# A change to a kernel

A Trainium2 kernel in raw Bass. Each change is traced through the code before it is run; then its result is given, and at the end why.

## The inputs

From the reference program:

~~~python
kernel_name = 'mk_gnn_ffn_d4_gnn_r32_9fc779'
~~~

The reference program's inputs, by name, type and shape:

~~~text
x: float32 [3125, 256]
src: int32 [50000]
dst: int32 [50000]
L0_gnn_W: float32 [4, 64, 256]
L0_gnn_attn: float32 [4, 128]
L0_ffn_gate_w: float32 [256, 8]
L0_ffn_gate_b: float32 [8]
L0_ffn_w1: float32 [8, 256, 1024]
L0_ffn_b1: float32 [8, 1024]
L0_ffn_w2: float32 [8, 1024, 256]
L0_ffn_b2: float32 [8, 256]
L1_gnn_W1: float32 [256, 256]
L1_gnn_b1: float32 [256]
L1_gnn_W2: float32 [256, 256]
L1_gnn_b2: float32 [256]
L1_gnn_wa1: float32 [256]
L1_gnn_ba1: float32 [1]
L1_gnn_wa2: float32 [256]
L1_gnn_ba2: float32 [1]
L1_ffn_Wg: float32 [8, 256]
L1_ffn_bg: float32 [8]
L1_ffn_W1: float32 [8, 1024, 256]
L1_ffn_b1: float32 [8, 1024]
L1_ffn_W2: float32 [8, 256, 1024]
L1_ffn_b2: float32 [8, 256]
L2_gnn_W: float32 [256, 256]
L2_gnn_b: float32 [256]
L2_ffn_gamma: float32 [256]
L2_ffn_beta: float32 [256]
L2_ffn_Wr: float32 [256, 8]
L2_ffn_br: float32 [8]
L2_ffn_W1: float32 [8, 256, 512]
L2_ffn_b1: float32 [8, 512]
L2_ffn_W2: float32 [8, 512, 256]
L2_ffn_b2: float32 [8, 256]
L3_gnn_w1: float32 [256, 256]
L3_gnn_b1: float32 [256]
L3_gnn_gamma: float32 [256]
L3_gnn_beta: float32 [256]
L3_gnn_w2: float32 [256, 256]
L3_gnn_b2: float32 [256]
L3_gnn_w_gcn: float32 [256, 256]
L3_gnn_b_gcn: float32 [256]
L3_ffn_Wg: float32 [256, 8]
L3_ffn_bg: float32 [8]
L3_ffn_W1: float32 [8, 256, 512]
L3_ffn_b1: float32 [8, 512]
L3_ffn_W2: float32 [8, 512, 256]
L3_ffn_b2: float32 [8, 256]
~~~

## The kernel

This version passes the check below. Parts that the changes do not touch are left out, as marked.

~~~python
from contextlib import ExitStack
import concourse.bass as bass
import concourse.mybir as mybir
ALU = mybir.AluOpType
ACT = mybir.ActivationFunctionType
AX = mybir.AxisListType.X
F32 = mybir.dt.float32
I32 = mybir.dt.int32
N = 3125
P = 128
T = -(-N // P)
NP = T * P
LAST = N - (T - 1) * P
U = 5
G = T // U
D = 256
# ... lines 17 to 19 left out
HD = D // HEADS
EXPERTS = 8
SLOTS = 128
# ... lines 23 to 36 left out
    def sb(self, name, shape, dt=F32):
        return self.ctx.enter_context(self.nc.sbuf_tensor(f"{self.name}_{name}", shape, dt))
    def ps(self, name, shape=(128, 512)):
        return self.ctx.enter_context(self.nc.psum_tensor(f"{self.name}_{name}", list(shape), F32))
    def sem(self, name):
        s = self.nc.alloc_semaphore(f"{self.name}_{name}")
        self.sems.append(s)
        return s
# ... lines 45 to 49 left out
def turns(eng, body, last=G):
    body(0)
    with eng.Fori(1, last - 1) as g:
        body(g)
    body(last - 1)
def ago(g, k, n):
    return (g, k - n) if k >= n else (g - 1, k - n + U)
def bcast(row, parts):
    return bass.AP(tensor=row.tensor, offset=row.offset, ap=[[0, parts]] + [list(x) for x in row.ap])
class Kernel:
    def __init__(self, nc, inp, out):
# ... lines 61 to 72 left out
        def sb(name, shape, dt=F32):
            return self.ctx.enter_context(nc.sbuf_tensor(name, shape, dt))
# ... lines 75 to 88 left out
        self.a2 = sb("a2", [P, T])
# ... lines 90 to 96 left out
def constants(K):
    nc = K.nc
    with Phase(nc, "const") as ph:
        dumped = ph.sb("dumped", [SLOTS, 2, D])
        made, written = ph.sem("made"), ph.sem("written")
        with nc.Block() as block:
            @block.sync
            def _(e):
                e.dma_start(K.xres[0:N, :].rearrange("n d -> (n d)").rearrange("(a b) -> a b", a=P), K.inp["x"].rearrange("n d -> (n d)").rearrange("(a b) -> a b", a=P)).then_inc(written, 16)
                e.wait_ge(made, 1)
                e.dma_start(K.xres[N:NP, :], dumped[0:NP - N, 0, :]).then_inc(written, 16)
                e.dma_start(K.xres[NP:NP + SLOTS, :], dumped[:, 1, :]).then_inc(written, 16)
                e.wait_ge(written, 48)
            @block.gpsimd
            def _(e):
                approx = dict(allow_small_or_imprecise_dtypes=True)
                e.memset(dumped[:], 0.0).then_inc(made, 1)
                e.memset(K.ident[:], 0.0).then_inc(made, 1)
                e.memset(K.upto[:], 1.0).then_inc(made, 1)
                e.memset(K.ones[:], 1.0)
                e.memset(K.real[:], 1.0).then_inc(made, 1)
                e.wait_ge(made, 4)
# ... lines 119 to 131 left out
        self.eng, self.sem, self.n = eng, sem, 0
# ... lines 133 to 137 left out
def node_stats(e, link, x, st, mean, rstd, sq, diff, power, x_in=None, each=16):
# ... lines 139 to 145 left out
    link(e.tensor_tensor(diff[:], me, mo, ALU.subtract))
# ... lines 147 to 155 left out
def inverse_root(e, link, x, root, tmp, power):
    asked, given, n = power
    e.sem_inc(asked, 1)
# ... lines 159 to 161 left out
    link(e.tensor_tensor(tmp[:], root[:], root[:], ALU.mult))
    link.settle()
    link(e.tensor_tensor(tmp[:], tmp[:], x[:], ALU.mult))
    link.settle()
    link(e.tensor_scalar(tmp[:], tmp[:], -0.5, 1.5, ALU.mult, ALU.add))
    link.settle()
    link(e.tensor_tensor(x[:], tmp[:], root[:], ALU.mult))
# ... lines 169 to 176 left out
def project(K, layer, w, M, bias, finish_steps):
    nc = K.nc
    with Phase(nc, f"proj{layer}") as ph:
        F = finish_steps(K, ph)
        x = ph.sb("x", [P, T, D])
        if "tile" in F:
            y, y_turn = ph.sb("y", [P, T, D]), ph.sb("y_turn", [P, U, M])
# ... lines 184 to 195 left out
        xn_made, turned, xT_made, y_sum, y_made, step = (ph.sem(n) for n in ("xn_made", "turned", "xT_made", "y_sum", "y_made", "step"))
        finished, row_turned, row_made, stored, tile_done = (ph.sem(n) for n in ("finished", "row_turned", "row_made", "stored", "tile_done"))
        base = {}
        power = (ph.sem("var_ready"), ph.sem("rstd_ready"), 1)
        with nc.Block() as block:
            @block.sync
            def _(e):
# ... lines 203 to 208 left out
                for dst, src in F.get("loads", []):
# ... lines 210 to 212 left out
                if "tile" in F:
                    for g in range(G):
                        e.wait_ge(tile_done, F["tile_steps"] * U * (g + 1))
                        of = slice(g * U, (g + 1) * U)
                        for dst, src in F["stores"](x, y):
# ... lines 218 to 220 left out
                if "tile" not in F:
                    for dst, src in F["stores"](x, y):
                        e.dma_start(dst, src).then_inc(stored, 16)
                        k += 1
                if F.get("rows"):
                    e.wait_ge(row_made, 1)
                    for dst, src in F["row_stores"]:
# ... lines 228 to 230 left out
            base["w"] = 16 * (1 + (bias is not None) + len(F.get("loads", [])))
            @block.tensor
            def _(e):
                e.wait_ge(w_in, base["w"])
                def product(g, k):
                    t, s = g * U + k, SLOT[k]
                    e.wait_ge(xT_made, t + 1)
                    if not (isinstance(t, int) and t < 3):
                        e.wait_ge(y_made, t - BACK[k] + 1)
# ... lines 240 to 242 left out
                def body(g):
                    for k in range(U):
                        t, s = g * U + k, SLOT[k]
                        e.wait_ge(xn_made, t + 1)
                        if not (isinstance(t, int) and t < 3):
                            e.wait_ge(xT_made, t - BACK[k] + 1)
                        for h in range(H):
                            ins = e.transpose(xT_ps[s][:, h * P:(h + 1) * P], xn[:, k, h * 128:(h + 1) * 128], K.ident[0:P, 0:P])
                        ins.then_inc(turned, 1)
                        if not (isinstance(t, int) and t < 1):
                            product(*ago(g, k, 1))
                turns(e, body)
                product(G - 1, U - 1)
                if F.get("rows"):
                    src, cols = F["rows"]
                    e.wait_ge(finished, 1)
                    e.transpose(row_ps[0][0:cols, 0:P], src, K.ident[0:P, 0:P]).then_inc(row_turned, 1)
            @block.scalar
            def _(e):
                root_of(e, power, sq, rstd)
                def body(g):
                    for k in range(U):
                        t = g * U + k
                        s = SLOT[k]
                        e.wait_ge(turned, t + 1)
# ... lines 268 to 274 stand in the diff
                node_stats(e, link, x, st, mean, rstd, sq, diff, power, x_in)
                e.wait_ge(w_in, base["w"])
                def normalise(g, k):
                    t = g * U + k
                    if not (isinstance(t, int) and t < U):
                        e.wait_ge(turned, t - U + 1)
                        if added is not None:
                            e.wait_ge(added, t - U + 1)
                    e.tensor_scalar(xn[:, k, :], x[:, bass.ds(t, 1), :].rearrange("p a d -> p (a d)"), mean[:, bass.ds(t, 1)], rstd[:, bass.ds(t, 1)],
                                    ALU.subtract, ALU.mult).then_inc(xn_made, 1)
                def collect(g, k):
                    t = g * U + k
                    e.wait_ge(y_sum, t + 1)
# ... lines 288 to 293 stand in the diff
                        e.tensor_tensor(o, y_ps[SLOT[k]][0:P, 0:M], bsb[:], ALU.add).then_inc(y_made, 1)
                    if F.get("add_xn"):
# ... lines 296 to 313 stand in the diff
                if "tile" in F:
                    e.wait_ge(tile_done, F["tile_steps"] * T)
                else:
                    F["finish"](e, link, y)
                    link.settle()
                e.sem_inc(finished, 1)
                if F.get("rows"):
                    src, cols = F["rows"]
                    e.wait_ge(row_turned, 1)
                    e.tensor_copy(F["rows_sb"][0:cols, :], row_ps[0][0:cols, 0:P]).then_inc(row_made, 1)
def project_attention(K):
    def steps(K, ph):
        tmp = ph.sb("tmp", [P, T, D])
        feat = ph.sb("feat", [P, T, HEADS * (HD + 1)])
        att = ph.sb("att", [P, 2, HD])
        rows = ph.sb("rows", [HEADS * T, P])
        def finish(e, link, y):
            for i, into in enumerate((K.a_src, K.b_dst)):
                for h in range(HEADS):
                    link(e.tensor_tensor(tmp[:, :, h * HD:(h + 1) * HD], y[:, :, h * HD:(h + 1) * HD],
                                         att[:, i:i + 1, :].broadcast_to([P, T, HD]), ALU.mult))
                link.settle()
                for h in range(HEADS):
                    link(e.tensor_reduce(into[:, h, :], tmp[:, :, h * HD:(h + 1) * HD], AX, ALU.add))
# ... lines 338 to 350 left out
ROWS = 100
# ... lines 352 to 357 left out
UROW = 4
def edge_ranges(K):
    nc = K.nc
    FP16 = mybir.dt.float16
    with Phase(nc, "rng") as ph:
        raw = ph.sb("raw", [ROWS, 2, 4 * EP], I32)
        val = ph.sb("val", [ROWS, 2, 4 * EP])
        low, high = ph.sb("low", [ROWS, UROW]), ph.sb("high", [ROWS, UROW])
# ... lines 366 to 385 left out
        loaded, made, valued, turned, step, ended, turned2, edged, turned3 = (
            ph.sem(n) for n in ("loaded", "made", "valued", "turned", "step", "ended", "turned2", "edged", "turned3"))
        with nc.Block() as block:
            @block.sync
            def _(e):
                for i, n in enumerate(("src", "dst")):
                    e.dma_start(raw[:, i, :], K.inp[n].rearrange("(a x) -> a x", a=ROWS)).then_inc(loaded, 16)
                e.wait_ge(rowed, 1)
                e.dma_start(K.dst_row, val16[:]).then_inc(row_stored, 16)
                e.wait_ge(row_stored, 16)
            @block.gpsimd
            def _(e):
                approx = dict(allow_small_or_imprecise_dtypes=True)
                e.iota(number[:, 0, :], pattern=[[1, UROW]], base=1, channel_multiplier=UROW, **approx).then_inc(made, 1)
                e.iota(number[:, 1, :], pattern=[[-1, UROW]], base=ETILES, channel_multiplier=-UROW, **approx).then_inc(made, 1)
                e.iota(win_low[:], pattern=[[DW, NWIN]], base=0, channel_multiplier=0, **approx).then_inc(made, 1)
            @block.tensor
            def _(e):
                e.wait_ge(valued, 2)
                for i in range(2):
                    for b in range(4):
                        ins = e.transpose(tp[i][0:EP, b * ROWS:(b + 1) * ROWS], val[:, i, b * EP:(b + 1) * EP], K.ident[0:ROWS, 0:ROWS])
                    ins.then_inc(turned, 1)
                e.wait_ge(windowed, 1)
                for i in range(2):
                    e.transpose(wl[0:1, i * ROWS:(i + 1) * ROWS], win[:, i:i + 1], K.ident[0:ROWS, 0:ROWS]).then_inc(turned4, 1)
                e.wait_ge(ended, 1)
                for i in range(2):
                    e.transpose(er[i][0:NWIN, 0:ROWS], ends[:, i, :], K.ident[0:ROWS, 0:ROWS]).then_inc(turned2, 1)
                e.wait_ge(edged, 1)
                for i in range(2):
                    e.transpose(fl[0:1, i * NWIN:(i + 1) * NWIN], edge[:, i:i + 1], K.ident[0:NWIN, 0:NWIN]).then_inc(turned3, 1)
            @block.vector
            def _(e):
# ... lines 420 to 427 left out
                e.wait_ge(made, 3)
                tiles = val[:, 1, :].rearrange("a (m x) -> a m x", m=UROW)
                link(e.tensor_reduce(low[:], tiles, AX, ALU.min))
# ... lines 431 to 433 left out
                link(e.tensor_reduce(win[:, 0:1], low[:], AX, ALU.min))
# ... lines 435 to 439 left out
                e.sem_inc(windowed, 1)
                for m in range(UROW):
                    link(e.tensor_scalar(m1[:, m, :], win_low[:], float(DW), low[:, m:m + 1], ALU.add, ALU.is_gt))
# ... lines 443 to 450 left out
                e.sem_inc(ended, 1)
# ... lines 452 to 472 left out
                do(e.scalar_tensor_tensor(out=many_w, in0=wl[0:1, ROWS:2 * ROWS], scalar=1.0, in1=first_w, op0=ALU.add, op1=ALU.subtract))
                do(e.tensor_tensor_scan(before_w, one[:], many_w, 0.0, ALU.mult, ALU.add))
                do(e.tensor_tensor(before_w, before_w, many_w, ALU.subtract))
# ... lines 476 to 494 left out
                e.sem_inc(edged, 1)
# ... lines 496 to 510 left out
def count_edges(K):
    nc = K.nc
    NB = 7
    BF16, FP16 = mybir.dt.bfloat16, mybir.dt.float16
    RING = 2
    widths = [min(4, T - 4 * b) for b in range(NB)]
    with Phase(nc, "cnt") as ph:
# ... lines 518 to 536 left out
        root, tmp = ph.sb("root", [P, T]), ph.sb("tmp", [P, T])
# ... lines 538 to 542 left out
        numbered, seen, passed, step, ready, zeroed, row_turned, asked, given = (
            ph.sem(n) for n in ("numbered", "seen", "passed", "step", "ready", "zeroed", "row_turned", "asked", "given"))
# ... lines 545 to 561 left out
        with nc.Block() as block:
            @block.gpsimd
            def _(e):
                approx = dict(allow_small_or_imprecise_dtypes=True)
                e.memset(blank[:], 0.0).then_inc(blank_made, 1)
                e.iota(lanes[:], pattern=[[1, P]], base=0, channel_multiplier=0, **approx).then_inc(numbered, 1)
                e.iota(cells[:].rearrange("p (h t d) -> p h t d", h=2, t=T), pattern=[[DW * DW // 2, 2], [1, T], [DW, DW // 2]], base=0, channel_multiplier=0, **approx).then_inc(numbered, 1)
                e.iota(offset[:], pattern=[[DW * DW, NWIN]], base=0, channel_multiplier=0, **approx).then_inc(numbered, 1)
            @block.sync
            def _(e):
# ... lines 572 to 576 left out
                def keep_counts(g, k):
                    j = g * U + k
                    e.wait_ge(copied, NB * (j + 1))
                    e.sem_inc(seen, 1)
                    e.dma_start(K.adjT[bass.ds(j * P, P), :], cnt_sb[:, SLOT[k], :]).then_inc(kept[k], 16)
                def body(g):
                    for k in range(U):
                        j = g * U + k
                        e.wait_ge(stripped, 2 * WPT * (j + 1))
                        e.sem_inc(seen, 1)
                        e.dma_start(adj3[:, :, bass.ds(j * P, P)], strip[:, SLOT[k], :, :]).then_inc(laid[k], 16)
                        if late(j, 1):
                            keep_counts(*ago(g, k, 1))
# ... lines 590 to 596 left out
            def _(e):
                e.sem_inc(used, RING)
# ... lines 599 to 641 left out
            def _(e):
                e.wait_ge(zeroed, 2)
                def mark(g, k):
# ... lines 645 to 648 left out
                    e.activation(gone[:], cnt_sb[:, SLOT[k], :], ACT.Relu, bias=far[:], scale=-FAR).then_inc(gone_made, 1)
# ... lines 650 to 664 left out
                def body(g):
                    for k in range(U):
                        j = g * U + k
                        strip_free(g, k)
                        for i in range(WPT):
                            e.wait_ge(counted, WPT * j + i + 1)
                            for h in range(2):
                                c0 = i * DW + h * DW // 2
                                e.copy(strip[:, SLOT[k], :, c0:c0 + DW // 2], acc[i % 2][h][:, 0:HALF].rearrange("p (t d) -> p t d", t=T)).then_inc(stripped, 1)
# ... lines 674 to 687 left out
            def _(e):
# ... lines 689 to 692 left out
                def maximum(g, k, h):
                    j = g * U + k
                    if h == 0:
# ... lines 696 to 698 left out
                        e.sem_inc(passed, 1)
                    if h >= 2 or late(j, 1):
                        e.wait_ge(top_made, HEADS * j + h - 1)
                        e.sem_inc(passed, 1)
# ... lines 703 to 707 left out
                def body(g):
                    for k in range(U):
                        j = g * U + k
                        for i in range(WPT):
# ... lines 712 to 717 left out
                            def unit(t, p):
                                e.wait_ge(used, p + 1)
                                into = bass.ds(p % RING, 1)
# ... lines 721 to 756 left out
def aggregate(K, layer, passes, matrix, M, feat_cols, weigh=None, scale=None):
# ... lines 758 to 760 left out
    WMAX = 13 * P
    with Phase(nc, f"agg{layer}") as ph:
        block_sb = ph.sb("block", [P, U, WMAX])
# ... lines 764 to 771 left out
        if attention:
            low = ph.sb("low", [P, 3, 2, WMAX])
# ... lines 774 to 776 left out
            part = ph.sb("part", [P, 13, 2, HD])
# ... lines 778 to 780 left out
        sums = ph.sb("sums", [M, 2, WMAX])
# ... lines 782 to 802 left out
        with nc.Block() as block:
# ... lines 804 to 824 left out
                    def body(g):
                        for k in range(U):
                            t = g * U + k
                            i = q * T + t
                            if not (isinstance(i, int) and i < U):
                                e.wait_ge(used, i - U + 1)
                            e.dma_start(block_sb[:, k, 0:sum(chunks)], matrix[bass.ds(t * P, P), first * P:first * P + sum(chunks)]).then_inc(block_in[k], 16)
                            e.dma_start(feat[:, k, :], K.feat[bass.ds(t * P, P), fc:fc + 2 * M]).then_inc(block_in[k], 16)
# ... lines 833 to 906 left out
                def body(g):
                    for k in range(U):
                        block_of(q * T + g * U + k, g, k)
                        if q > 0 and k == 0 and isinstance(g, int) and g == 0:
                            evacuate(q - 1)
# ... lines 912 to 915 left out
            def _(e):
# ... lines 917 to 926 left out
                for q in range(len(passes)):
# ... lines 928 to 953 left out
                    if weigh:
                        e.wait_ge(exp_made, 2 * NW * T * (q + 1) if attention else T * (q + 1))
                        e.sem_inc(rows_used, 1)
            @block.vector
            def _(e):
# ... lines 959 to 961 left out
                def evacuate(q):
# ... lines 963 to 967 left out
                    for c, w in enumerate(chunks):
                        e.tensor_copy(sums[:, 1, c0:c0 + w], ps[4 + c][0:M, 0:w]).then_inc(copied, 1)
# ... lines 970 to 972 left out
                    if attention:
# ... lines 974 to 986 left out
                        e.tensor_tensor(x[:, q % 2, 0:count, :], x[:, q % 2, 0:count, :], part[:, 0:count, :, :].rearrange("p j i f -> p j (i f)"), ALU.add).then_inc(x_made, 1)
# ... lines 988 to 993 left out
                for q in range(len(passes)):
                    n = geometry(q)[1] * P
                    def weigh_block(i, g, k):
                        s = SLOT[k]
                        if attention:
                            for a in range(2):
                                e.wait_ge(exp_made, 2 * (NW * i + a) + 2)
                                e.tensor_tensor(wgt[:, s, a, 0:n], wgt[:, s, a, 0:n], low[:, s, a, 0:n], ALU.max).then_inc(max_made, 1)
# ... lines 1002 to 1010 left out
                    def split_features(i, g, k):
# ... lines 1012 to 1018 left out
                        e.tensor_tensor(lower[:, s, :], feat[:, k, :], top12[:, s, :], ALU.subtract).then_inc(split, 1)
# ... lines 1020 to 1025 left out
DENSE = 3
DENSE_TURNS = (T + 1) // 2
def edge_attention(K):
# ... lines 1029 to 1032 left out
    HF = HD + 1
    with Phase(nc, "att") as ph:
# ... lines 1035 to 1053 left out
        block_sb = ph.sb("block", [P, 2, DN])
# ... lines 1055 to 1058 left out
        numbered, tabled, zeroed, x_in, stored, tick, passed = (ph.sem(n) for n in ("numbered", "tabled", "zeroed", "x_in", "stored", "tick", "passed"))
# ... lines 1060 to 1062 left out
        hotT_made, hotT_used, summed, scored, exp_made, msg_made = (
            ph.sem(n) for n in ("hotT_made", "hotT_used", "summed", "scored", "exp_made", "msg_made"))
        hot_made, hot_used, agged, evicted, all_in, step, closing, x_made = (
            ph.sem(n) for n in ("hot_made", "hot_used", "agged", "evicted", "all_in", "step", "closing", "x_made"))
        spread, shifted, lowered, ones_made, dense_in = (ph.sem(n) for n in ("spread", "shifted", "lowered", "ones_made", "dense_in"))
# ... lines 1068 to 1102 left out
        with nc.Block() as block:
            @block.sync
            def _(e):
# ... lines 1106 to 1115 left out
                def body(r, dense, final):
                    if final:
                        return
                    for k in range(4):
                        c = 4 * r + k
                        e.wait_ge(gathered[k], 16 * CH * (r + 1))
                        e.sem_inc(tick, 1)
                        load_index(r + 1, k)
                        e.wait_ge(summed, c + 1)
                        e.sem_inc(tick, 1)
                        load_rows(r + 1, k)
# ... lines 1127 to 1132 left out
            def _(e):
                approx = dict(allow_small_or_imprecise_dtypes=True)
                e.iota(mine[:], pattern=[[P, T]], base=-SHIFT, channel_multiplier=1, **approx).then_inc(numbered, 1)
                e.iota(nodes[:], pattern=[[1, NP]], base=-SHIFT, channel_multiplier=0, **approx).then_inc(numbered, 1)
                e.memset(z_sb[:], 1.0).then_inc(ones_made, 1)
                first_g = first_group(e)
                def body(r, dense, final):
                    for k in range(4):
                        c = 4 * r + k
                        e.wait_ge(index_in[k], 16 * (r + 1))
                        if late(c, 4):
                            e.wait_ge(msg_made, c)
                        e.sem_inc(tick, 1)
                        for i in range(CH):
                            e.indirect_dma_start(got[:, k, i, :], None, K.feat, bass.IndirectOffsetOnAxis(ap=index[:, k, i:i + 1], axis=0)).then_inc(gathered[k], 16)
                groups(e, first_g, body, lambda: None)
            @block.tensor
            def _(e):
                e.sem_inc(hotT_used, 2)
                e.sem_inc(hot_used, 4)
# ... lines 1153 to 1161 left out
                def look_up(c, k, of_chunk):
                    if late(c, 2):
                        e.wait_ge(summed, c - 1)
# ... lines 1165 to 1172 left out
                def gather_sums(c, k, of_chunk):
                    e.wait_ge(msg_made, c + 4)
                    e.sem_inc(passed, 1)
# ... lines 1176 to 1200 left out
                def body(r, dense, final):
                    word = window_words(e, r, first_g)
                    for k in range(4):
                        c = 4 * r + k
                        if not (final and k >= 2):
                            look_up(c + 2, k + 2, word(k + 2))
                        gather_sums(c, k, word(k))
                        if dense == "both" and k == 1:
                            dense_sums(0 if isinstance(r, int) and r == 1 else 2 * r - 2, 1, r)
                        if dense == "both" and k == 3:
                            dense_sums(2 * r - 1, 0, r)
                def opening():
# ... lines 1213 to 1217 left out
                    e.sem_inc(passed, 1)
# ... lines 1219 to 1223 left out
            def _(e):
                e.sem_inc(evicted, 4)
                for v in range(2):
                    for h in range(HEADS):
                        e.wait_ge(spread, v * HEADS + h + 1)
                        e.copy(shift[:, v, h, :], ag[h][:, 0:DN]).then_inc(shifted, 1)
                e.wait_ge(lowered, 1)
# ... lines 1231 to 1235 left out
                def dense_load(t, i, n):
                    if late(n, 1):
                        e.wait_ge(dense_used[i], n)
                        e.sem_inc(passed, 1)
# ... lines 1240 to 1247 left out
                def body(r, dense, final):
                    word = window_words(e, r, first_g)
                    for k in range(4):
# ... lines 1251 to 1254 left out
                        def pair(w, p, again):
                            e.wait_ge(agged, p + 1)
                            e.copy(acc[:, bass.ds(w, 1), :].rearrange("p a f -> p (a f)"), ag[k][:, 0:FW]).then_inc(evicted, 1)
# ... lines 1258 to 1266 left out
                        if final and k == 3:
                            e.wait_ge(evicted, of_chunk[1] + of_chunk[2] + 4)
                            e.sem_inc(all_in, 1)
# ... lines 1270 to 1273 left out
                e.sem_inc(passed, 1)
# ... lines 1275 to 1278 left out
            def _(e):
                link = Chain(e, closing)
                e.sem_inc(msg_made, 3)
                e.memset(zero[:], 0.0).then_inc(zeroed, 1)
                e.memset(acc[:], 0.0).then_inc(zeroed, 1)
                e.tensor_scalar(a_low[:], K.a_src[:], 0.01, None, ALU.mult).then_inc(lowered, 1)
                e.tensor_copy(left[:].rearrange("p t v -> p v t"), K.bm[:].rearrange("p i h t -> p (i h) t")).then_inc(tabled, 1)
                for s in range(3):
                    e.wait_ge(tabled, 2 * s + 1)
                    e.tensor_copy(table[:, :, :, s], left[:]).then_inc(tabled, 1)
                    if s < 2:
                        e.wait_ge(tabled, 2 * s + 2)
                        e.tensor_tensor(left[:], left[:], table[:, :, :, s], ALU.subtract).then_inc(tabled, 1)
                e.wait_ge(numbered, 2)
                first_g = first_group(e)
                def compare_rows(k, round_, of_chunk):
                    e.wait_ge(row_in[k % 4], 16 * round_ + 16)
                    e.sem_inc(passed, 1)
# ... lines 1297 to 1300 left out
                def score(c, k, round_, of_chunk):
# ... lines 1302 to 1304 left out
                    e.sem_inc(passed, 1)
                    e.tensor_reduce(bme[:, k % 2, :], lk[k % 2][0:EP, 0:CH * V * 3].rearrange("p (v s) -> p v s", s=3), AX, ALU.add).then_inc(summed, 1)
                    e.wait_ge(gathered[k], 16 * CH * round_ + 16 * CH)
                    e.wait_ge(summed, c + 1)
# ... lines 1309 to 1312 left out
                def dense_weights(i, n):
                    e.wait_ge(dense_exp[i], 2 * n)
                    e.sem_inc(passed, 1)
# ... lines 1316 to 1347 left out
                for i in range(2):
                    e.wait_ge(dense_used[1], DENSE_TURNS)
                    sums = dn[i][:, 0:2 * DENSE * HF].rearrange("p (w h f) -> p w h f", h=2, f=HF)
                    link(e.tensor_copy(acc[:, 0:DENSE, 2 * i * HD:2 * (i + 1) * HD].rearrange("p w (h f) -> p w h f", h=2), sums[:, :, :, 0:HD]))
                    link(e.tensor_copy(acc[:, 0:DENSE, D + 2 * i:D + 2 * i + 2], sums[:, :, :, HD]))
# ... lines 1353 to 1362 left out
                    e.tensor_tensor(x[:, a:b, :], x[:, a:b, :], acc[:, a:b, 0:D], ALU.add).then_inc(x_made, 1)
def attend(K):
    with Phase(K.nc, "edges") as ph:
        K.dst_col = ph.sb("dst_col", [EP, ETILES])
        K.src_lo, K.key = ph.sb("src_lo", [EP, ETILES]), ph.sb("key", [EP, ETILES + QT - 1])
        K.lane_of = ph.sb("lane_of", [EP, ETILES + QT - 1], mybir.dt.float16)
        K.src_i = ph.sb("src_i", [EP, ETILES], I32)
        K.range_i = ph.sb("range_i", [1, 2, NWIN], I32)
        K.win_i = ph.sb("win_i", [1, NCH], I32)
        K.first_g = ph.sb("first_g", [1, 2], I32)
        K.bm = ph.sb("bm", [P, 2, HEADS, T])
        edge_ranges(K)
        project_attention(K)
        count_edges(K)
        edge_attention(K)
def project_gate(K):
# ... lines 1379 to 1403 stand in the diff
        )
    project(K, 1, K.inp["L1_W"], 2 * D, K.inp["L1_b"], steps)
def project_norm(K):
    def steps(K, ph):
        def tile(e, t, k, o, y, done):
            e.tensor_scalar(y[:, bass.ds(t, 1), :].rearrange("p a d -> p (a d)"), o, K.norm[:, bass.ds(t, 1)], None, ALU.mult).then_inc(done, 1)
        return dict(tile=tile, tile_steps=1, stores=lambda x, y: [(tiles_of(K.feat)[:, :, 0:D], y)])
    project(K, 2, K.inp["L2_W"], D, K.inp["L2_gnn_b"], steps)
CHUNKS = [(c, min(500, N - c)) for c in range(0, N, 500)]
def project_mlp(K):
    nc = K.nc
    NC = len(CHUNKS)
    with Phase(nc, "mlp3") as ph:
        x = ph.sb("x", [P, T, D])
        y = ph.sb("y", [P, T, D])
# ... lines 1419 to 1436 left out
        xn_made, turned, xT_made, summed, h1_made, affine, relu_made, h2_made, y_made, finished = (
            ph.sem(n) for n in ("xn_made", "turned", "xT_made", "summed", "h1_made", "affine", "relu_made", "h2_made", "y_made", "finished"))
        OUTS = H * NC
        with nc.Block() as block:
            @block.sync
            def _(e):
                for g in range(G):
                    of = slice(g * U, (g + 1) * U)
                    e.dma_start(x[:, of, :], tiles_of(K.xres[0:NP, :])[:, of, :]).then_inc(x_in[g], 16)
                    e.dma_start(more[:, of, :], tiles_of(K.xres[ROWS_X:ROWS_X + NP, :])[:, of, :]).then_inc(x_in[g], 16)
                e.dma_start(w[:], K.inp["L3_W"]).then_inc(w_in, 16)
                e.dma_start(par[:], K.inp["L3_par"]).then_inc(w_in, 16)
                e.dma_start(bg[:], bcast(K.inp["L3_gnn_b_gcn"], P)).then_inc(w_in, 16)
                for g in range(G):
                    of = slice(g * U, (g + 1) * U)
                    e.wait_ge(finished, U * (g + 1))
                    e.dma_start(tiles_of(K.feat)[:, of, 0:D], y[:, of, :]).then_inc(stored, 16)
                    e.dma_start(tiles_of(K.xres[0:NP, :])[:, of, :], x[:, of, :]).then_inc(stored, 16)
                e.wait_ge(stored, 32 * G)
            @block.gpsimd
            def _(e):
                for g in range(G):
                    of = slice(g * U, (g + 1) * U)
                    e.wait_ge(x_in[g], 32)
                    e.tensor_tensor(x[:, of, :], x[:, of, :], more[:, of, :], ALU.add).then_inc(x_full[g], 1)
            @block.tensor
            def _(e):
                def turn(g):
                    for k in range(U):
                        t = g * U + k
                        e.wait_ge(xn_made, t + 1)
                        if not (isinstance(t, int) and t < 3):
# ... lines 1469 to 1472 left out
                turns(e, turn)
                e.wait_ge(w_in, 16 * 3)
                e.wait_ge(xT_made, T)
                for layer, src, gone in ((0, xT, h1_made), (1, h1, h2_made)):
                    for o in range(H):
                        for c, (c0, n) in enumerate(CHUNKS):
# ... lines 1479 to 1487 left out
                            ins.then_inc(summed, 1)
                e.wait_ge(h2_made, OUTS)
                for t in range(T):
                    if t >= 4:
                        e.wait_ge(y_made, t - 3)
                    for h in range(H):
                        ins = e.matmul(mm[t % 4][0:P, 0:D], xT[:, h, t * P:(t + 1) * P], w[:, 2, h, :], start=h == 0, stop=h == H - 1)
                    ins.then_inc(summed, 1)
            @block.scalar
            def _(e):
                root_of(e, (asked, given, 1), sq, rstd)
                def copy(g):
                    for k in range(U):
                        t = g * U + k
                        e.wait_ge(turned, t + 1)
                        e.copy(xT[:, :, bass.ds(t * P, P)], xT_ps[SLOT[k]][:, 0:H * P].rearrange("p (h n) -> p h n", h=H)).then_inc(xT_made, 1)
                turns(e, copy)
                e.wait_ge(w_in, 16 * 3)
                for o in range(H):
                    for c, (c0, n) in enumerate(CHUNKS):
                        i = o * NC + c
                        e.wait_ge(summed, i + 1)
# ... lines 1510 to 1512 left out
                for c, (c0, n) in enumerate(CHUNKS):
                    for o in range(H):
                        e.activation(h1[:, o, c0:c0 + n], h1[:, o, c0:c0 + n], ACT.Relu, bias=fadd[:, o:o + 1], scale=fmul[:, o:o + 1]).then_inc(relu_made, 1)
            @block.vector
            def _(e):
                link = Chain(e, step)
                node_stats(e, link, x, st, mean, rstd, sq, diff, (asked, given, 1), x_full, 1)
                def normalise(g):
                    for k in range(U):
                        t = g * U + k
                        if not (isinstance(t, int) and t < 3):
                            e.wait_ge(turned, t - BACK[k] + 1)
                        e.tensor_scalar(xn[:, SLOT[k], :], x[:, bass.ds(t, 1), :].rearrange("p a d -> p (a d)"), mean[:, bass.ds(t, 1)], rstd[:, bass.ds(t, 1)],
                                        ALU.subtract, ALU.mult).then_inc(xn_made, 1)
                turns(e, normalise)
                for o in range(H):
                    for c, (c0, n) in enumerate(CHUNKS):
# ... lines 1530 to 1543 left out
                link(e.tensor_tensor(fadd[:], par[:, 2, :], fadd[:], ALU.subtract))
                link.settle()
                e.sem_inc(affine, 1)
                link(e.tensor_tensor(x[:], x[:], bg[:].rearrange("p (a d) -> p a d", a=1).broadcast_to([P, T, D]), ALU.add))
                for o in range(H):
                    for c, (c0, n) in enumerate(CHUNKS):
                        i = o * NC + c
                        e.wait_ge(summed, OUTS + i + 1)
                        e.tensor_scalar(xT[:, o, c0:c0 + n], mm[i % 4][:, 0:n], par[:, 3, o:o + 1], None, ALU.add).then_inc(h2_made, 1)
                link.settle()
                def self_loop(t):
                    e.wait_ge(y_made, t + 1)
                    e.scalar_tensor_tensor(out=x[:, t, :], in0=y[:, t, :], scalar=K.norm_self[:, t:t + 1], in1=x[:, t, :], op0=ALU.mult, op1=ALU.add).then_inc(finished, 1)
                for t in range(T):
                    e.wait_ge(summed, 2 * OUTS + t + 1)
                    e.tensor_scalar(y[:, t, :], mm[t % 4][0:P, 0:D], K.norm_self[:, t:t + 1], None, ALU.mult).then_inc(y_made, 1)
# ... lines 1560 to 1565 left out
def gather_norm(K):
    aggregate(K, 2, HALVES, K.adj, 128, lambda p: 0, scale=K.norm)
def gather_gcn(K):
    aggregate(K, 3, HALVES, K.adj, 128, lambda p: 0, scale=K.norm_self)
CAPACITY = -(-5 * N // (4 * EXPERTS))
def route(K, layer, choices, w_load):
# ... lines 1572 to 1574 left out
    NB = 32 if choices == 1 else 56
# ... lines 1576 to 1578 left out
    with Phase(nc, f"route{layer}") as ph:
# ... lines 1580 to 1600 left out
        free = ph.sb("free", [SLOTS, NB])
# ... lines 1602 to 1613 left out
        with nc.Block() as block:
            @block.sync
            def _(e):
                load_x(e, K, x, x_in)
                e.dma_start(gw[:], K.inp[f"L{layer}_gate"]).then_inc(w_in, 16)
                e.dma_start(gb[:], bcast(K.inp[{0: "L0_ffn_gate_b", 1: "L1_ffn_bg", 2: "L2_ffn_br", 3: "L3_ffn_bg"}[layer]], P)).then_inc(w_in, 16)
                if pre:
                    e.dma_start(gain[:, 0, :], bcast(K.inp["L2_ffn_gamma"], P)).then_inc(w_in, 16)
                    e.dma_start(gain[:, 1, :], bcast(K.inp["L2_ffn_beta"], P)).then_inc(w_in, 16)
                w_load(e)
                e.wait_ge(xn_made, T)
                e.dma_start(tiles_of(K.xn), x[:]).then_inc(stored, 16)
                e.wait_ge(stored, 16)
# ... lines 1627 to 1655 left out
            def _(e):
                for i in range(rounds):
                    root_of(e, (asked, given, i + 1), sq, rstd)
                for t in range(T):
                    e.wait_ge(turned, t + 1)
                    if t >= 3:
                        e.wait_ge(scored, t - 2)
                    e.copy(xT[:, t % 3, :, :].rearrange("p h n -> p (h n)"), xT_ps[t % 3][:, 0:H * P]).then_inc(xT_made, 1)
                e.wait_ge(exp_asked, 1)
                if first:
                    e.activation(lg[:], lg[:], ACT.Exp).then_inc(exp_made, 1)
                elif layer < 3:
                    e.activation(best[:], best[:], ACT.Exp).then_inc(exp_made, 1)
            @block.vector
            def _(e):
# ... lines 1671 to 1687 left out
                if pre:
                    for g in range(G):
# ... lines 1690 to 1692 left out
                        e.sem_inc(xn_made, U)
# ... lines 1694 to 1697 left out
                if first:
                    do(e.tensor_reduce(best[:], lg[:], AX, ALU.max))
                    do(e.tensor_tensor(lg[:], lg[:], over(best[:]), ALU.subtract))
                    e.sem_inc(exp_asked, 1)
# ... lines 1702 to 1714 left out
                e.sem_inc(oh_made, 1)
                if first:
                    do(e.tensor_copy(wt[:, 0, :], top[:, 0, :]))
                elif layer == 3:
                    do(e.memset(wt[:], 1.0))
                    e.sem_inc(exp_asked, 1)
                else:
                    do(e.tensor_tensor(best[:], top[:, 1, :], top[:, 0, :], ALU.subtract))
                    e.sem_inc(exp_asked, 1)
# ... lines 1724 to 1794 left out
def experts(K, layer, choices, F, func):
    nc = K.nc
    NB = 32 if choices == 1 else 56
# ... lines 1798 to 1803 left out
    with Phase(nc, f"ffn{layer}") as outer:
# ... lines 1805 to 1813 left out
        with Phase(nc, f"blk{layer}") as ph:
# ... lines 1815 to 1829 left out
            tick, turned, xT_made, passed = (ph.sem(n) for n in ("tick", "turned", "xT_made", "passed"))
            h_sum, h_act, y_sum, y_biased, y_made, guard = (
# ... lines 1832 to 1841 left out
                def _(e):
                    def body(g):
                        of = experts_of(e, g)
                        for s in range(B4):
                            b = g * B4 + s
                            if late(b, B4):
                                e.wait_ge(h_act, FC * (b - B4 + 1))
                                e.sem_inc(passed, 1)
                            e.dma_start(w1[:, s, :], inp[f"L{layer}_w1b"][bass.ds(of[s], 1), :, :].rearrange("a p f -> p (a f)")).then_inc(w1_in[s], 16)
                    loop(e, body)
# ... lines 1852 to 1905 left out
                    def body(g):
                        of = experts_of(e, g)
                        for s in range(B4):
                            b = g * B4 + s
                            if not (isinstance(g, int) and b + 2 >= NB):
                                turn_x(b + 2, (s + 2) % B4, g + (s + 2) // B4)
                            if not (isinstance(g, int) and b + 1 >= NB):
                                expand(b + 1, (s + 1) % B4, g + (s + 1) // B4)
                            contract(b, s % 2, of[s])
                    loop(e, body)
                @block.scalar
                def _(e):
                    def body(g):
                        for s4 in range(B4):
                            b, s = g * B4 + s4, s4 % 2
                            if late(b, 2):
                                e.wait_ge(y_sum, b - 1)
                            for c in range(FC):
                                if c % 4 == 0:
                                    e.wait_ge(h_sum, FB * b + c // 4 + 1)
                                e.activation(hidT[:, s, c, :], h_ps[s][c // 4][:, (c % 4) * 128:(c % 4 + 1) * 128], func,
                                             bias=w1[:, s4, H * F + c:H * F + c + 1]).then_inc(h_act, 1)
                    loop(e, body)
# ... lines 1929 to 1987 left out
            def _(e):
                for g in range(G):
                    of = slice(g * C, (g + 1) * C)
                    e.dma_start(x[:, of], flat(K.xres[0:N, :])[:, of]).then_inc(x_in[g], 16)
                    e.dma_start(more[:, of], flat(K.xres[2 * ROWS_X:2 * ROWS_X + N, :])[:, of]).then_inc(x_in[g], 16)
                for g in range(G):
                    of = slice(g * C, (g + 1) * C)
                    e.wait_ge(full, g + 1)
                    e.dma_start(flat(K.out)[:, of], x[:, of]).then_inc(written, 16)
                e.wait_ge(written, 16 * G)
            @block.vector
            def _(e):
                for g in range(G):
                    of = slice(g * C, (g + 1) * C)
                    e.wait_ge(x_in[g], 32)
                    e.tensor_tensor(x[:, of], x[:, of], more[:, of], ALU.add).then_inc(full, 1)
# ... lines 2004 to 2014 left out
    K = Kernel(nc, inp, out)
# ... lines 2016 to 2019 left out
def layouts(a):
# ... lines 2021 to 2039 left out
    for i, (n1, n2) in enumerate((("w1", "w2"), ("W1", "W2"), ("W1", "W2"), ("W1", "W2"))):
# ... lines 2041 to 2043 left out
        F = w1.shape[2]
# ... lines 2045 to 2057 left out
~~~

## The check

Each version is built for the chip and then run in the instruction-level simulator with its race detector on. The run must end, and the outputs must be finite and agree with the reference within bounds. A version can fail by a data race, a semaphore race, a deadlock, NaN or inf, wrong values, a read of memory that it has not written, or a refusal by the build. The simulator fills memory that was never written with NaN and refuses most reads of bytes that still belong to an earlier tile.

## Change 1, to the kernel above

~~~diff
--- before.py
+++ after.py
@@ -268,7 +268,21 @@
                         if not (isinstance(t, int) and t < 3):
                             e.wait_ge(y_sum, t - BACK[k] + 1)
                         e.copy(xT[:, s, :, :].rearrange("p h n -> p (h n)"), xT_ps[s][:, 0:H * P]).then_inc(xT_made, 1)
+                        if "bend" in F and not (isinstance(t, int) and t < 2):
+                            put(*ago(g, k, 2))
+                def put(g, k):
+                    F["put"](e, g * U + k, k, y_turn[:, k, :], y, tile_done)
                 turns(e, body)
+                if "bend" in F:
+                    put(G - 1, U - 2)
+                    put(G - 1, U - 1)
+            @block.gpsimd
+            def _(e):
+                def body(g):
+                    for k in range(U):
+                        F["bend"](e, g * U + k, k, y_turn[:, k, :], y, y_made, tile_done)
+                if "bend" in F:
+                    turns(e, body)
             @block.vector
             def _(e):
                 link = Chain(e, step)
@@ -288,6 +302,8 @@
                     o = y[:, bass.ds(t, 1), :].rearrange("p a d -> p (a d)")
                     if "tile" in F:
                         o = y_turn[:, k, :]
+                    if "bend" in F and not (isinstance(t, int) and t < U):
+                        e.wait_ge(tile_done, F["tile_steps"] * (t - U + 1))
                     if bias is None:
                         e.tensor_copy(o, y_ps[SLOT[k]][0:P, 0:M]).then_inc(y_made, 1)
                     else:
@@ -296,18 +312,37 @@
                         xt = x[:, bass.ds(t, 1), :].rearrange("p a d -> p (a d)")
                         e.wait_ge(xn_made, t + 1)
                         e.tensor_tensor(xt, xt, xn[:, k, :], ALU.add).then_inc(added, 1)
+                    if "bend" in F:
+                        return
                     if "tile" in F:
                         e.wait_ge(y_made, t + 1)
                         F["tile"](e, t, k, o, y, tile_done)
+                def later(g, k):
+                    F["tile"](e, g * U + k, k, y_turn[:, k, :], y, tile_done)
+                def latest(g, k):
+                    F["keep"](e, g * U + k, k, tile_done)
                 added = ph.sem("added") if F.get("add_xn") else None
                 def body(g):
                     for k in range(U):
                         normalise(g, k)
                         if not (isinstance(g, int) and g * U + k < 2):
                             collect(*ago(g, k, 2))
+                        if "bend" in F and not (isinstance(g, int) and g * U + k < 3):
+                            later(*ago(g, k, 3))
+                        if "bend" in F and not (isinstance(g, int) and g * U + k < 4):
+                            latest(*ago(g, k, 4))
                 turns(e, body)
                 collect(G - 1, U - 2)
+                if "bend" in F:
+                    later(G - 1, U - 3)
+                    latest(G - 1, U - 4)
                 collect(G - 1, U - 1)
+                if "bend" in F:
+                    later(G - 1, U - 2)
+                    latest(G - 1, U - 3)
+                    later(G - 1, U - 1)
+                    latest(G - 1, U - 2)
+                    latest(G - 1, U - 1)
                 e.wait_ge(y_made, T)
                 if added is not None:
                     e.wait_ge(added, T)
@@ -1379,25 +1414,37 @@
     def steps(K, ph):
         tmp = ph.sb("tmp", [P, U, 2, D])
         sums = ph.sb("sums", [P, 2, U])
-        leaky, dotted, passed = ph.sem("leaky"), ph.sem("dotted"), ph.sem("passed")
+        leaky, dotted, passed, summed, bent = ph.sem("leaky"), ph.sem("dotted"), ph.sem("passed"), ph.sem("summed"), ph.sem("bent")
+        putted, lowered = ph.sem("putted"), ph.sem("lowered")
+        low = ph.sb("low", [P, U, 2 * D])
         wa = ph.sb("wa", [P, 2, D])
         ba = ph.sb("ba", [P, 2])
         a1 = ph.sb("a1", [P, T])
         rows = ph.sb("rows", [T, P])
-        def tile(e, t, k, o, y, done):
-            e.scalar_tensor_tensor(out=o, in0=o, scalar=0.2, in1=o, op0=ALU.mult, op1=ALU.max).then_inc(leaky, 1)
+        def bend(e, t, k, o, y, made, done):
+            e.wait_ge(made, t + 1)
+            e.sem_inc(bent, 1)
+            e.tensor_scalar(low[:, k, :], o, 0.2, None, ALU.mult).then_inc(lowered, 1)
+            e.wait_ge(lowered, t + 1)
+            e.tensor_tensor(o, o, low[:, k, :], ALU.max).then_inc(leaky, 1)
+        def put(e, t, k, o, y, done):
             e.wait_ge(leaky, t + 1)
             e.sem_inc(passed, 1)
-            for i in range(2):
-                e.tensor_tensor_reduce(tmp[:, k, i, :], o[:, i * D:(i + 1) * D], wa[:, i, :], 1.0, 0.0, ALU.mult, ALU.add, sums[:, i, k:k + 1]).then_inc(dotted, 1)
-            e.wait_ge(dotted, 2 * (t + 1))
+            e.copy(y[:, bass.ds(t, 1), :].rearrange("p a d -> p (a d)"), o[:, D:2 * D]).then_inc(putted, 1)
+        def tile(e, t, k, o, y, done):
+            e.wait_ge(leaky, t + 1)
+            e.sem_inc(dotted, 1)
             for i, into in enumerate((a1, K.a2)):
-                e.tensor_scalar(into[:, bass.ds(t, 1)], sums[:, i, k:k + 1], ba[:, i:i + 1], None, ALU.add).then_inc(done, 1)
-            e.tensor_copy(y[:, bass.ds(t, 1), :].rearrange("p a d -> p (a d)"), o[:, D:2 * D]).then_inc(done, 1)
+                e.tensor_tensor_reduce(tmp[:, k, i, :], o[:, i * D:(i + 1) * D], wa[:, i, :], 1.0, ba[:, i:i + 1], ALU.mult, ALU.add, sums[:, i, k:k + 1]).then_inc(summed, 1)
+        def keep(e, t, k, done):
+            e.wait_ge(summed, 2 * (t + 1))
+            e.wait_ge(putted, t + 1)
+            for i, into in enumerate((a1, K.a2)):
+                e.tensor_copy(into[:, bass.ds(t, 1)], sums[:, i, k:k + 1]).then_inc(done, 1)
         return dict(
             loads=[(wa[:, i, :], bcast(K.inp[f"L1_gnn_wa{i + 1}"], P)) for i in range(2)]
             + [(ba[:, i:i + 1], bcast(K.inp[f"L1_gnn_ba{i + 1}"], P)) for i in range(2)],
-            add_xn=True, tile=tile, tile_steps=3,
+            add_xn=True, tile=tile, bend=bend, put=put, keep=keep, tile_steps=2,
             stores=lambda x, y: [(tiles_of(K.feat)[:, :, 0:D], y), (tiles_of(K.xres[0:NP, :]), x)],
             rows=(a1[:], T), rows_sb=rows,
             row_stores=[(K.row_a1.rearrange("o (t p) -> (o t) p", p=P), rows[:])],
~~~

### Trace

1. Hunks in order.
 - Scalar queue of `project`: `put(*ago(g, k, 2))` after the xT copy, with two trailing puts; touches `y`, `y_turn`, `leaky`, `passed`, `putted`.
 - New gpsimd program: `F["bend"]` per tile under `turns`; touches `y_turn`, `low`, `y_made`, `bent`, `lowered`, `leaky`.
 - `collect`: a `tile_done` wait for t >= 5, and an early `return` under "bend".
 - Vector `body` and tail: `later` lags 3, `latest` lags 4.
 - `project_gate`: new semaphores `summed`, `bent`, `putted`, `lowered`; new buffer `low` [P, 5, 512]; `tile` split into `bend`, `put`, `tile`, `keep`; `tile_steps` 3 becomes 2; `ba` moves into `tensor_tensor_reduce`.

2. Constants: N = 3125 gives T = 25, U = 5, G = 5. M is 512 for the gate. `low` costs 5*512*4 = 10240 bytes per partition. The printed large tiles of this phase are x 25600, y 25600, y_turn 10240 and tmp 10240 bytes. With about 208 KiB usable, 10 KiB is modest. The persistent buffers are mostly left out, so no total can be formed.

3. Do the lags cover every tile once? In `body(0)`, collect runs for k = 2, 3, 4 (tiles 0, 1, 2), later for k = 3, 4 (tiles 0, 1), latest for k = 4 (tile 0). In a middle trip at k = 0, `ago(g, 0, 4)` gives (g-1, 1), which is tile t-4. At t = 24: collect 22, later 21, latest 20. The tail is collect 23, later 22, latest 21, collect 24, later 23, latest 22, later 24, latest 23, latest 24. All 25 occur, in ascending order. Scalar puts: k = 2 of trip 0 gives tile 0, t = 24 gives 22, and the tail gives 23 and 24. Complete.

4. Can gpsimd read `y_turn` early? `bend` has `e.wait_ge(made, t + 1)`, and `made` is `y_made`, incremented by the bias add that writes slot k. Between its own two instructions stands `e.wait_ge(lowered, t + 1)`, so `low` is complete before the max reads it. The bytes are SBUF, which GpSimd may touch, and every core stays in its own partitions. fp32 multiply by an immediate and elementwise max are ordinary forms.

5. Is a reused slot of `y_turn` free? Take t = 5, slot 0. After the bias add that fills it, its readers and writers for tile 0 were gpsimd (`leaky`), the two vector reductions (`summed`) and the scalar copy (`putted`). `collect(5)` waits `tile_done >= 2*(5-5+1)` = 2. Those two increments come from `keep(0)`, which waits `summed >= 2` and `putted >= 1`; the reductions and the copy each waited `leaky >= 1`. All three engines are behind that one wait. For t = 24 the value is 40, needing tiles 0 to 19; latest 20 is already issued in the queue.

6. Does gpsimd overwrite `low[:, k, :]` while the earlier max reads it? `bend(5)` does not wait `leaky` itself. It waits `y_made >= 6`, raised by `collect(5)`, which passed `tile_done >= 2`, which follows `leaky >= 1`. The chain is transitive but unbroken. The same wait protects `tmp[:, k, i, :]` and `sums[:, i, k:k + 1]`: `later(5)` follows `collect(5)` on the vector queue, and the tile-0 copies out of `sums` are what raised `tile_done`.

7. Could `tile_done` be met by the wrong increments? Only the two copies of `keep` raise it, all on VectorE, whose queue the Trainium skill's PSUM page calls strict FIFO. At t = 5 (body t = 7) `keep` has been issued for tiles 0 to 2, up to 6 counts, but the first two counts are tile 0's in queue order. `summed` is likewise vector only, `putted` scalar only, `leaky` and `lowered` gpsimd only. The old `passed` moved wholly to scalar. No semaphore has two incrementing engines.

8. Is there a wait cycle? In vector body t, `latest(t-4)` waits `putted >= t-3`. That put sits in scalar body t-2, needing `turned` for t-2, hence `normalise(t-2)`, two bodies earlier. It also needs `leaky` of t-4, from `collect(t-4)`, which was in vector body t-2. Scalar's `y_sum` wait in body t-2 needs at the latest a product issued in tensor body t-3 (lag 2 if a slot repeats after two tiles). That product waits for older `xT_made` and `y_made`. `later(t-3)` waits for gpsimd on `collect(t-3)`, one body earlier. Everything points backwards. In the tail, `latest(22)` needs put 22 from scalar body 24; puts 23 and 24 follow, each needing collects already issued before the matching `later`. No cycle.

9. Are the stores still complete? Sync waits `tile_done >= 10*(g+1)`. `keep` waits `putted`, so scalar's writes to `y` precede the count. The x addition (`added`) sits in `collect`, earlier on the vector queue than the same tile's `keep`, under FIFO order. `a1` and `K.a2` are the very outputs of `keep`. The final `e.wait_ge(tile_done, F["tile_steps"] * T)` is 50 = 2*25, matching, before `finished` lets PE transpose `a1`.

10. The removed waits: `e.wait_ge(y_made, t + 1)` before the tile is replaced by gpsimd's wait plus `leaky`. `e.wait_ge(dotted, 2 * (t + 1))` becomes the `summed` wait. The y copy formerly on vector is covered by `putted`.

11. Does `ba` as the start value change the result or legality? Formerly the fifth position was 0.0 with op1 add, then `ba` was added by `tensor_scalar`. Now the pointer `ba[:, i:i + 1]` is in that position, so the accumulated sum starts from `ba`, the same value up to rounding. `ba` arrives through `loads`, counted in `base["w"]`, which vector waits for before any collect. A [P, 1] fp32 scalar operand is a form the Trainium skill gives VectorE in general; whether this builder method takes a pointer there is not printed. `sums` then holds the finished scores and `keep` merely copies them.

12. Other layers: without "bend" the new vector and scalar branches are skipped and the gpsimd program is empty. The new closures naming `y_turn` are never called for layer 0. `project_norm` keeps `tile_steps=1` and the old path. The names `low` and `summed` carry the phase prefix, and no printed name of this phase collides.

13. Weighing: no printed line leaves an access unordered or a count short. The riskiest new access is gpsimd's in-place bend against the next `collect` of the slot, closed by `e.wait_ge(tile_done, F["tile_steps"] * (t - U + 1))` together with `keep`'s two waits. The residual risk is the build's acceptance of the pointer start value. The forecast is a pass.

Verdict before the run: it passes the check (chance of passing: 79 in 100).

### Result

The version was refused by the build.

~~~text
AssertionError: tensor_tensor on nc.gpsimd: max with in0 dt.float32, in1 dt.float32 and out dt.float32 has no Pool-engine datapath: with a floating-point out the Pool engine runs only pow, or add, subtract and mult on floating-point inputs (neuron-cc: NCC_IBIR766 "the Pool engine only supports pow/add/subtract/mult for float TensorTensor", or NCC_IXCG966 / NCC_IXCG083 when in0 is a 32- or 64-bit integer); use nc.vector.tensor_tensor
  line 285, in _: turns(e, body)
  line 51, in turns: body(0)
  line 283, in body: F["bend"](e, g * U + k, k, y_turn[:, k, :], y, y_made, tile_done)
  line 1429, in bend: e.tensor_tensor(o, o, low[:, k, :], ALU.max).then_inc(leaky, 1)
~~~

## Why change 1 failed

Another version passed the same check. Against the failing version (the hunks that bear on the fault; 3 others are left out):

~~~diff
--- before.py
+++ after.py
@@ -269,13 +271,13 @@
                             e.wait_ge(y_sum, t - BACK[k] + 1)
                         e.copy(xT[:, s, :, :].rearrange("p h n -> p (h n)"), xT_ps[s][:, 0:H * P]).then_inc(xT_made, 1)
                         if "bend" in F and not (isinstance(t, int) and t < 2):
-                            put(*ago(g, k, 2))
-                def put(g, k):
-                    F["put"](e, g * U + k, k, y_turn[:, k, :], y, tile_done)
+                            part(*ago(g, k, 2))
+                def part(g, k):
+                    F["part"](e, g * U + k, k, y_turn[:, k, :], y, y_made)
                 turns(e, body)
                 if "bend" in F:
-                    put(G - 1, U - 2)
-                    put(G - 1, U - 1)
+                    part(G - 1, U - 2)
+                    part(G - 1, U - 1)
             @block.gpsimd
             def _(e):
                 def body(g):
@@ -1415,36 +1419,40 @@
         tmp = ph.sb("tmp", [P, U, 2, D])
         sums = ph.sb("sums", [P, 2, U])
         leaky, dotted, passed, summed, bent = ph.sem("leaky"), ph.sem("dotted"), ph.sem("passed"), ph.sem("summed"), ph.sem("bent")
-        putted, lowered = ph.sem("putted"), ph.sem("lowered")
-        low = ph.sb("low", [P, U, 2 * D])
+        parted = ph.sem("parted")
+        up, down, dot = (ph.sb(n, [P, U, 2 * D]) for n in ("up", "down", "dot"))
         wa = ph.sb("wa", [P, 2, D])
         ba = ph.sb("ba", [P, 2])
         a1 = ph.sb("a1", [P, T])
         rows = ph.sb("rows", [T, P])
+        def preset(e, which):
+            e.sem_inc({"parted": parted, "summed": summed}[which], 2 * U)
+        def free(e, t):
+            e.wait_ge(parted, 2 * (t + 1))
+        def part(e, t, k, o, y, made):
+            e.wait_ge(made, t + 1)
+            e.wait_ge(summed, 2 * (t + 1))
+            e.sem_inc(passed, 1)
+            e.activation(up[:, k, :], o, ACT.Relu).then_inc(parted, 1)
+            e.activation(down[:, k, :], o, ACT.Relu, scale=-0.2).then_inc(parted, 1)
         def bend(e, t, k, o, y, made, done):
-            e.wait_ge(made, t + 1)
+            e.wait_ge(parted, 2 * (t + 1 + U))
             e.sem_inc(bent, 1)
-            e.tensor_scalar(low[:, k, :], o, 0.2, None, ALU.mult).then_inc(lowered, 1)
-            e.wait_ge(lowered, t + 1)
-            e.tensor_tensor(o, o, low[:, k, :], ALU.max).then_inc(leaky, 1)
-        def put(e, t, k, o, y, done):
-            e.wait_ge(leaky, t + 1)
-            e.sem_inc(passed, 1)
-            e.copy(y[:, bass.ds(t, 1), :].rearrange("p a d -> p (a d)"), o[:, D:2 * D]).then_inc(putted, 1)
+            e.tensor_tensor(y[:, bass.ds(t, 1), :].rearrange("p a d -> p (a d)"), up[:, k, D:2 * D], down[:, k, D:2 * D], ALU.subtract).then_inc(leaky, 1)
+            e.tensor_tensor(dot[:, k, :], up[:, k, :], down[:, k, :], ALU.subtract).then_inc(leaky, 1)
         def tile(e, t, k, o, y, done):
-            e.wait_ge(leaky, t + 1)
+            e.wait_ge(leaky, 2 * (t + 1))
             e.sem_inc(dotted, 1)
-            for i, into in enumerate((a1, K.a2)):
-                e.tensor_tensor_reduce(tmp[:, k, i, :], o[:, i * D:(i + 1) * D], wa[:, i, :], 1.0, ba[:, i:i + 1], ALU.mult, ALU.add, sums[:, i, k:k + 1]).then_inc(summed, 1)
+            for i in range(2):
+                e.tensor_tensor_reduce(tmp[:, k, i, :], dot[:, k, i * D:(i + 1) * D], wa[:, i, :], 1.0, ba[:, i:i + 1], ALU.mult, ALU.add, sums[:, i, k:k + 1]).then_inc(summed, 1)
         def keep(e, t, k, done):
-            e.wait_ge(summed, 2 * (t + 1))
-            e.wait_ge(putted, t + 1)
+            e.wait_ge(summed, 2 * (t + 1 + U))
             for i, into in enumerate((a1, K.a2)):
                 e.tensor_copy(into[:, bass.ds(t, 1)], sums[:, i, k:k + 1]).then_inc(done, 1)
         return dict(
             loads=[(wa[:, i, :], bcast(K.inp[f"L1_gnn_wa{i + 1}"], P)) for i in range(2)]
             + [(ba[:, i:i + 1], bcast(K.inp[f"L1_gnn_ba{i + 1}"], P)) for i in range(2)],
-            add_xn=True, tile=tile, bend=bend, put=put, keep=keep, tile_steps=2,
+            add_xn=True, tile=tile, bend=bend, part=part, keep=keep, free=free, preset=preset, tile_steps=2,
             stores=lambda x, y: [(tiles_of(K.feat)[:, :, 0:D], y), (tiles_of(K.xres[0:NP, :]), x)],
             rows=(a1[:], T), rows_sb=rows,
             row_stores=[(K.row_a1.rearrange("o (t p) -> (o t) p", p=P), rows[:])],
~~~

The rule comes from the message: with a floating-point out, the Pool engine's `tensor_tensor` runs only pow, add, subtract and mult. The change moves the gate's leaky ReLU from VectorE, where it was one `scalar_tensor_tensor` with `op1=ALU.max`, into `bend`, run under `@block.gpsimd`. There `e.tensor_scalar(low[:, k, :], o, 0.2, None, ALU.mult)` builds. The next compute call, `e.tensor_tensor(o, o, low[:, k, :], ALU.max)`, has fp32 inputs and output and is refused in `body(0)`, before any simulation.

The skill's GPSIMD engine-selection table lists "Elementwise add/mul/max" as roughly 2× slower on GPSIMD for two inputs. Read as saying that max runs there, it disagrees with the message, which decides this build.

The repair cures the fault. `part` computes `up` = Relu(o) and `down` = Relu(-0.2·o) on ScalarE, and Pool only runs `ALU.subtract`. For o ≥ 0 this gives o - 0; for o < 0 it gives 0 - (-0.2·o) = 0.2·o, the same function. The presets, `free` and shifted counts order the new buffers rather than remove the refusal.

On a chip. The build refuses this version, so no program exists and nothing reaches a chip.

The trace in hindsight. Step 4 went wrong: "fp32 multiply by an immediate and elementwise max are ordinary forms." Engine, memory and partitions were checked, but the ALU operation was called ordinary with no check that Pool accepts it. The printed code gave the operation, the engine and the dtype: `ALU.max`, `@block.gpsimd`, and `sb` buffers defaulting to `F32`. The only other printed Pool `tensor_tensor`, in `project_mlp`, uses `ALU.add`, so nothing printed vouched for max there.

Step 13 then put the residual build risk on the pointer start value `ba[:, i:i + 1]`. That was the wrong place: the passing version keeps that operand and builds.

Recounted, the lags in step 3, the slot count of 2 at t = 5 and 40 at t = 24, and the final 50 agree with the code. Those ordering arguments for the failing version were not run. Step 9 rests the `x` addition on VectorE queue order, as the kernel before the change, which passes, also does.

To carry over. When elementwise work moves from VectorE to Pool, check each `tensor_tensor` for its ALU operation and dtypes against what Pool accepts: by the message, with a float out only pow, or add, subtract and mult on float inputs.
